# A change to a kernel

A Trainium2 kernel in Tile. Each change is traced through the code before it is run; then its result is given, and at the end why.

## The inputs

From the reference program:

~~~python
kernel_name = 'mk_prb_d2_jaxref_r4_4eaf77'
~~~

The reference program's inputs, by name, type and shape:

~~~text
L0_attn_x: float32 [8, 512, 256]
L0_attn_W_qkv: float32 [256, 768]
L0_attn_b_qkv: float32 [768]
L0_ffn_centroids: float32 [8, 256]
L0_ffn_ln_g: float32 [8, 256]
L0_ffn_ln_b: float32 [8, 256]
L0_ffn_w1: float32 [8, 1024, 256]
L0_ffn_b1: float32 [8, 1024]
L0_ffn_w2: float32 [8, 256, 1024]
L0_ffn_b2: float32 [8, 256]
L1_attn_Wqkv_w: float32 [768, 256]
L1_attn_Wqkv_b: float32 [768]
L1_attn_conv_w: float32 [256, 256, 3]
L1_attn_conv_b: float32 [256]
L1_attn_out_w: float32 [256, 256]
L1_attn_out_b: float32 [256]
L1_ffn_U1: float32 [256, 64]
L1_ffn_V1: float32 [64, 1024]
L1_ffn_b1: float32 [1024]
L1_ffn_U2: float32 [1024, 64]
L1_ffn_V2: float32 [64, 256]
L1_ffn_b2: float32 [256]
~~~

## The kernel

This version passes the check below. Parts that the changes do not touch are left out, as marked.

~~~python
from contextlib import ExitStack
import concourse.bass as bass
import concourse.tile as tile
from concourse import mybir
from concourse.bass import IndirectOffsetOnAxis
from concourse.masks import make_identity, make_upper_triangular
from concourse._compat import with_exitstack
F32 = mybir.dt.float32
BF16 = mybir.dt.bfloat16
I32 = mybir.dt.int32
AF = mybir.ActivationFunctionType
ALU = mybir.AluOpType
AX = mybir.AxisListType
ET = mybir.EngineType
PSUM = bass.MemoryType.PSUM
DRAM = bass.MemoryType.DRAM
P = 128
NB = 8
S = 512
D = 256
NC = S // P
NT = NB * NC
HG = 4
HD = 16
PH = 32
NE = 8
FF = 1024
NFC = FF // P
EPS = 1e-5
NEG = -1e30
TB = 256
NBLK = NB * S // TB + NE - 1
RANK = 64
STEPS = 8
LEAD = STEPS + 2
N_LATE = 4
MOE_PER_STEP = 2.5
LAG = 5
O_W1 = 0
O_W2 = O_W1 + 2 * FF
O_G = O_W2 + NFC * D
O_B = O_G + 2
O_B1 = O_B + 2
O_B2 = O_B1 + NFC
ROW = O_B2 + D
class At:
    def __init__(self, t):
        self.t = t
class Work:
    def __init__(self):
        self.due = []
        self.n = 0
        self.stream = iter(())
        self.gate = 0
        self.room = 0.0
    def add(self, earliest, deadline, cost, fn):
        self.due.append((deadline, self.n, earliest, cost, fn))
        self.n += 1
        self.due.sort(key=lambda d: d[:2])
    def before(self, t):
        while self.due and self.due[0][0] <= t:
            _, _, _, cost, fn = self.due.pop(0)
            self.room -= cost
            fn()
    def fill(self, t, per_step):
        self.room = min(self.room + per_step, 2 * per_step)
        while self.room > 0:
            ready = [d for d in self.due if d[2] <= t]
            if ready and ready[0][0] <= t + 4:
                d = ready[0]
            else:
                cost = next(self.stream, None) if self.gate <= t else None
                if isinstance(cost, At):
                    self.gate = cost.t
                    continue
                if cost is not None:
                    self.room -= cost
                    continue
                if not ready:
                    return
                d = ready[0]
            self.due.remove(d)
            self.room -= d[3]
            d[4]()
    def drain(self):
        while self.due:
            self.due.pop(0)[4]()
        for _ in self.stream:
            pass
@with_exitstack
def block_kernel(ctx: ExitStack, tc: tile.TileContext, x, a0_wqk, a0_bqk, a0_wv, a0_bv, cent, experts,
                 a1_wqk, a1_bqk, a1_wv, a1_bv, conv_w, conv_b, out_w, out_b, u1, v1, f_b1, u2, v2, f_b2, out):
    nc = tc.nc
    ctx.enter_context(tc.manual_schedule(engines={ET.PE, ET.DVE, ET.Activation, ET.Pool}))
    xr = x.rearrange("b (c p) d -> b p c d", p=P)
    outr = out.rearrange("b (c p) d -> b p c d", p=P)
    const = ctx.enter_context(tc.tile_pool(name="const", bufs=1))
    big = ctx.enter_context(tc.tile_pool(name="big", bufs=NB))
    work = ctx.enter_context(tc.tile_pool(name="work", bufs=2))
    small = ctx.enter_context(tc.tile_pool(name="small", bufs=4))
    ps_sc = ctx.enter_context(tc.tile_pool(name="ps_sc", bufs=1, space=PSUM))
    ps_av = ctx.enter_context(tc.tile_pool(name="ps_av", bufs=1, space=PSUM))
    ps_mm = ctx.enter_context(tc.tile_pool(name="ps_mm", bufs=3, space=PSUM))
    dram = ctx.enter_context(tc.tile_pool(name="dram", bufs=1, space=DRAM))
    acc = []
    for b in range(NB):
        a = big.tile([P, NC, D], F32, tag="acc", name=f"acc{b}")
        nc.sync.dma_start(out=a, in_=xr[b])
        acc.append(a)
    ident = const.tile([P, P], F32, name="ident")
    make_identity(nc, ident)
    ident_bf = const.tile([P, P], BF16, name="ident_bf")
    nc.vector.tensor_copy(ident_bf, ident)
    mask_t = const.tile([P, P], BF16, name="mask_t")
    nc.gpsimd.memset(mask_t, 0.0)
    nc.gpsimd.affine_select(
        out=mask_t, in_=mask_t, pattern=[[1, P]], compare_op=ALU.is_ge, fill=NEG, base=0, channel_multiplier=-1
    )
    cmask = const.tile([P, S], F32, name="cmask")
    nc.gpsimd.memset(cmask, 0.0)
    nc.gpsimd.affine_select(
        out=cmask[:, S - P :], in_=cmask[:, S - P :], pattern=[[-1, P]], compare_op=ALU.is_ge, fill=NEG, base=0,
        channel_multiplier=1,
    )
    vbuf = []
    def value_buffer(pool):
        v = pool.tile([P, NC, 16, PH], F32, name=f"v{len(vbuf)}")
        nc.gpsimd.memset(v, 0.0)
        nc.gpsimd.memset(v[:, :, :, HD : HD + 1], 1.0)
        vbuf.append(v)
    for _ in range(2):
        value_buffer(const)
    mbuf = []
    for i in range(2):
        m = const.tile([P, NC, 4, PH], F32, name=f"m{i}")
        nc.gpsimd.memset(m, 0.0)
        mbuf.append(m)
    def mm_tile(name):
        return ps_mm.tile([P, 512], F32, tag="mm", name=name)
    class Norms:
        def __init__(self, pool, bs, nm, twice):
            self.bs, self.nm, self.twice = bs, nm, twice
            n = len(bs) * NC
            self.mv = pool.tile([P, n, 2], F32, name=f"mv{nm}", bufs=1)
            self.rs = pool.tile([P, 2 if twice else 1, n], F32, name=f"rs{nm}", bufs=1)
            self.nm_t = pool.tile([P, n], F32, name=f"nm{nm}", bufs=1)
        def stats(self, i):
            src = acc[self.bs[i]]
            st = small.tile([P, NC, 6], F32, tag="st", name=f"st{self.nm}_{i}")
            for c in range(NC):
                nc.vector.bn_stats(st[:, c, :], src[:, c, :])
                nc.vector.bn_aggr(self.mv[:, i * NC + c, :], st[:, c, :])
        def close(self):
            rs = self.rs
            nc.vector.tensor_scalar(rs[:, 0, :], self.mv[:, :, 1], EPS, None, ALU.add)
            if self.twice:
                nc.vector.tensor_scalar(rs[:, 1, :], self.mv[:, :, 1], 1.0 + EPS, EPS * EPS, ALU.mult, ALU.add)
            nc.scalar.activation(rs, rs, AF.Sqrt)
            nc.vector.reciprocal(rs, rs)
            nc.vector.scalar_tensor_tensor(self.nm_t, self.mv[:, :, 0], -1.0, rs[:, 0, :], ALU.mult, ALU.mult)
        def norm(self, i, dst):
            for c in range(NC):
                n = i * NC + c
                nc.scalar.activation(
                    dst[:, c, :], acc[self.bs[i]][:, c, :], AF.Identity, bias=self.nm_t[:, n : n + 1],
                    scale=self.rs[:, 0, n : n + 1],
                )
    def to_features(src, dst, off, k, nm):
        ps = mm_tile(f"tf{nm}_{k}")
        for c in range(NC):
            nc.tensor.transpose(ps[:, c * P : (c + 1) * P], src[:, c, k * P : (k + 1) * P], ident)
        if k == 0:
            nc.vector.tensor_copy(dst[:, k, off : off + S], ps)
        else:
            nc.scalar.copy(dst[:, k, off : off + S], ps)
    def project(w, col, bias, src, dst, nm, eng):
        ps = mm_tile(f"pj{nm}")
        for k in range(2):
            nc.tensor.matmul(
                ps, lhsT=w[:, k, col : col + P], rhs=src[:, k, :], start=(k == 0), stop=(k == 1)
            )
        if eng == "v":
            nc.vector.tensor_scalar(dst, ps, bias, None, ALU.add)
        else:
            nc.scalar.activation(dst, ps, AF.Identity, bias=bias)
    def values(w, bias, src, dst, h, nm):
        ps = mm_tile(f"vl{nm}_{h}")
        for j in range(2):
            c = 2 * h + j
            for k in range(2):
                nc.tensor.matmul(
                    ps[:, j * D : (j + 1) * D],
                    lhsT=src[:, k, c * P : (c + 1) * P],
                    rhs=w[:, k, :],
                    start=(k == 0),
                    stop=(k == 1),
                )
        for j in range(2):
            nc.vector.tensor_tensor(
                dst[:, 2 * h + j, :, 0:HD],
                ps[:, j * D : (j + 1) * D].rearrange("p (h d) -> p h d", d=HD),
                bias.rearrange("p (h d) -> p h d", d=HD),
                ALU.add,
            )
    n_job = [0]
    class Job:
        def __init__(self, nm, causal, scale, v, g, done):
            self.nm, self.causal, self.scale, self.v, self.g, self.done = nm, causal, scale, v, g, done
            self.q = self.k = None
            self.m = mbuf[n_job[0] % 2]
            n_job[0] += 1
            self.e = {}
            self.av = None
            self.qcs = (0, 3, 2, 1) if causal else (0, 1, 2, 3)
        def scores(self, i):
            qc, pr = self.qcs[i // 2], i % 2
            nk = (qc + 1) * P if self.causal else S
            ps = ps_sc.tile([P, 2, S], F32, tag="mx", name=f"mx{self.nm}_{qc}_{pr}")
            mm = [
                lambda h=h: nc.tensor.matmul(
                    ps[:, h % 2, :nk],
                    lhsT=self.q[h * PH : (h + 1) * PH, qc * P : (qc + 1) * P],
                    rhs=self.k[h * PH : (h + 1) * PH, :nk],
                    start=True,
                    stop=True,
                )
                for h in (2 * pr, 2 * pr + 1)
            ]
            def after():
                if not self.causal:
                    nc.vector.tensor_reduce(
                        self.m[:, qc, 2 * pr : 2 * pr + 2, HD : HD + 1], ps[:, :, :nk], AX.X, ALU.max, negate=True
                    )
                    return
                for h in (2 * pr, 2 * pr + 1):
                    junk = l1.tile([P, S], BF16, tag="junk", name=f"jk{self.nm}_{qc}_{h}")
                    nc.vector.tensor_tensor_reduce(
                        out=junk[:, :nk], in0=ps[:, h % 2, :nk], in1=cmask[:, S - nk :], scale=1.0, scalar=-3e38,
                        op0=ALU.add, op1=ALU.max, accum_out=self.m[:, qc, h, HD : HD + 1],
                    )
            return mm, after
        def shift(self):
            ps = mm_tile(f"mt{self.nm}")
            for qc in range(NC):
                nc.tensor.transpose(
                    ps[:, qc * P : (qc + 1) * P], self.m[:, qc, :, :].rearrange("p h r -> p (h r)"), ident
                )
            nc.vector.tensor_tensor(self.q, self.q, ps, ALU.subtract if self.causal else ALU.add)
        def exps(self, i):
            kc, pr = i // 2, 1 - i % 2
            lo = kc * P if self.causal else 0
            ps = ps_sc.tile([P, 2, S], F32, tag="sc", name=f"sc{self.nm}_{kc}_{pr}")
            mm = [
                lambda h=h: nc.tensor.matmul(
                    ps[:, h % 2, lo:],
                    lhsT=self.k[h * PH : (h + 1) * PH, kc * P : (kc + 1) * P],
                    rhs=self.q[h * PH : (h + 1) * PH, lo:],
                    start=True,
                    stop=not self.causal,
                )
                for h in (2 * pr, 2 * pr + 1)
            ]
            def after():
                if self.causal:
                    for h in range(2):
                        nc.tensor.matmul(
                            ps[:, h, lo : lo + P], lhsT=ident_bf, rhs=mask_t, start=False, stop=True
                        )
                e = work.tile([P, 2, S], F32, tag="e", name=f"e{self.nm}_{kc}_{pr}", bufs=4)
                nc.scalar.activation(e[:, :, lo:], ps[:, :, lo:], AF.Exp, scale=self.scale)
                self.e[kc, pr] = e
            return mm, after
        def attend(self, kc):
            if kc == 0:
                self.av = ps_av.tile([P, S], F32, tag="av", name=f"av{self.nm}")
# ... lines 276 to 285 left out
    def run(jobs, work_of, per_step):
        total = STEPS * len(jobs) + LEAD + 2
        for t in range(total):
            work_of.t = t
            work_of.before(t)
            j, i = divmod(t, STEPS)
            mm, after = [], []
            if j < len(jobs):
                m, a = jobs[j].scores(i)
                mm += m
                after.append(a)
            j2, i2 = divmod(t - LEAD, STEPS)
            if 0 <= j2 < len(jobs):
                m, a = jobs[j2].exps(i2)
                mm += m
                after.append(a)
            for f in mm:
                f()
            for f in after:
                f()
            if i == 0 and 0 < j <= len(jobs):
                jobs[j - 1].shift()
            work_of.fill(t, per_step(t))
            j3, i3 = divmod(t - LEAD - 2, STEPS)
            if 0 <= j3 < len(jobs) and i3 % 2 == 0:
                jobs[j3].attend(i3 // 2)
                if i3 // 2 == NC - 1:
                    jobs[j3].done(jobs[j3], t)
        work_of.drain()
    def second_norm(bs, nm, pause):
        norms = Norms(mid, bs, nm, False)
        fgs = {}
        def gather(b):
            fgs[b] = mid.tile([P, NC, D], F32, tag="fg", name=f"fg{b}", bufs=2)
            for c in range(NC):
                t = b * NC + c
                nc.gpsimd.indirect_dma_start(
                    out=fgs[b][:, c, :],
                    out_offset=None,
                    in_=fs_d[:, :],
                    in_offset=IndirectOffsetOnAxis(ap=pos_i[:, t : t + 1], axis=0),
                )
# ... lines 328 to 339 left out
        for i in range(len(bs) + 1):
            if i < len(bs):
                b = bs[i]
                yns[b] = work.tile([P, NC, D], F32, tag="o", name=f"yn{b}")
                norms.norm(i, yns[b])
                nc.gpsimd.tensor_tensor(acc[b], acc[b], ob_sb.unsqueeze(1).to_broadcast([P, NC, D]), ALU.add)
            if i > 0:
                b = bs[i - 1]
                t = big.tile([P, 2, S], F32, tag="xT", name=f"yT{b}")
# ... lines 349 to 352 left out
    xT = []
    pos_i = const.tile([P, NT], I32, name="pos_i")
    alpha = const.tile([P, NT], F32, name="alpha")
    wrow_i = const.tile([P, NBLK], I32, name="wrow_i")
    hs_d = dram.tile([NBLK * TB, D], F32, name="hs_d")
    fs_d = dram.tile([NBLK * TB, D], F32, name="fs_d")
    xT1 = []
    mids = ExitStack()
    mid = mids.enter_context(tc.tile_pool(name="mid", bufs=1, side="right"))
    u1_sb = mid.tile([P, 2, 2, RANK], F32, name="u1_sb")
    v1_sb = mid.tile([P, FF], F32, name="v1_sb")
    v2_sb = mid.tile([P, D], F32, name="v2_sb")
    fb1_sb = mid.tile([P, NFC], F32, name="fb1_sb")
    u2_sb = mid.tile([P, NFC, RANK], F32, name="u2_sb")
    ob_sb = mid.tile([P, D], F32, name="ob_sb")
    def load_ffn():
        for i in range(2):
            r = slice(i * RANK, (i + 1) * RANK)
            nc.sync.dma_start(out=u1_sb[:, :, i, :], in_=u1)
            nc.sync.dma_start(out=v1_sb[r, :], in_=v1)
            nc.sync.dma_start(out=v2_sb[r, :], in_=v2)
        nc.sync.dma_start(out=fb1_sb, in_=f_b1)
        nc.sync.dma_start(out=u2_sb, in_=u2)
    with ExitStack() as l0:
        w0 = l0.enter_context(tc.tile_pool(name="w0", bufs=1))
        q0 = l0.enter_context(tc.tile_pool(name="q0", bufs=3))
        wqk0 = w0.tile([P, 2, 2 * HG * P], F32, name="wqk0")
        nc.scalar.dma_start(out=wqk0, in_=a0_wqk)
        bqk0 = w0.tile([P, 2 * HG], F32, name="bqk0")
        nc.scalar.dma_start(out=bqk0, in_=a0_bqk)
        wv0 = w0.tile([P, 2, D], F32, name="wv0")
        nc.scalar.dma_start(out=wv0, in_=a0_wv)
        bv0 = w0.tile([P, D], F32, name="bv0")
        nc.scalar.dma_start(out=bv0, in_=a0_bv)
        cent_sb = w0.tile([P, 2, NE], F32, name="cent_sb")
        nc.scalar.dma_start(out=cent_sb, in_=cent)
        later = ExitStack()
        pre = later.enter_context(tc.tile_pool(name="pre", bufs=1))
        aff = pre.tile([P, NT, NE], F32, name="aff")
        zeros = pre.tile([P, 2 * D], F32, name="zeros")
        nc.gpsimd.memset(zeros, 0.0)
        hs_z = hs_d.rearrange("(n p r) d -> n p (r d)", p=P, r=2)
        h0 = []
        def first_norm(norms, i):
            b = norms.bs[i]
            xn = work.tile([P, NC, D], F32, tag="o", name=f"xn{b}")
            norms.norm(i, xn)
            h = pre.tile([P, NC, D], F32, tag="h0", name=f"h0_{b}", bufs=NB)
# ... lines 401 to 409 left out
        def first_features(b, xn):
            t = big.tile([P, 2, S], F32, tag="xT", name=f"xT{b}")
            for k in range(2):
                to_features(xn, t, 0, k, f"a{b}")
            xT.append(t)
# ... lines 415 to 428 left out
        def pt(shape, name, tag=None, bufs=1):
            return pre.tile(shape, F32, name=name, tag=tag or name, bufs=bufs)
# ... lines 431 to 530 left out
        class Block:
            def __init__(self, moe, n):
                self.moe, self.n = moe, n
                self.w = moe.tile([P, ROW], F32, tag="w", name=f"w{n}")
                nc.gpsimd.indirect_dma_start(
                    out=self.w[:, :],
                    out_offset=None,
                    in_=experts,
                    in_offset=IndirectOffsetOnAxis(ap=wrow_i[:, n : n + 1], axis=0),
                )
                self.hs = moe.tile([P, TB // P, D], F32, tag="hs", name=f"hs{n}", bufs=1)
                nc.sync.dma_start(
                    out=self.hs, in_=hs_d[n * TB : (n + 1) * TB, :].rearrange("(j p) d -> p j d", p=P)
                )
            def features(self):
# ... lines 546 to 552 left out
                self.hsT = self.moe.tile([P, 2, TB], F32, tag="hsT", name=f"hsT{n}", bufs=1)
# ... lines 554 to 562 left out
            def hidden(self, f2):
                n, w = self.n, self.w
                if f2 == 0:
                    self.hT = self.moe.tile([P, NFC, TB], F32, tag="hT", name=f"hT{n}", bufs=1)
# ... lines 567 to 586 left out
            def output(self, q):
# ... lines 588 to 601 left out
                f = self.moe.tile([P, TB // P, D], F32, tag="f", name=f"f{n}", bufs=1)
# ... lines 603 to 611 left out
        def stream():
# ... lines 613 to 632 left out
            moe = later.enter_context(tc.tile_pool(name="moe", bufs=2, reuse_waits="tile"))
            load_ffn()
            nc.sync.dma_start(out=ob_sb, in_=out_b)
            fb2_sb = work.tile([P, D], F32, tag="og", name="fb2_sb")
# ... lines 637 to 656 left out
        todo = Work()
        def l0_done(job, t):
            tr = work.tile([P, 16, PH], F32, tag="av_sb", name=f"avt{job.nm}")
            nc.vector.transpose(tr, job.av.rearrange("p (a s) -> p s a", s=16))
            rec = small.tile([P, 16, 1], F32, tag="rec", name=f"rec{job.nm}")
            nc.vector.reciprocal(rec, tr[:, :, HD : HD + 1])
            o = work.tile([P, D], F32, tag="og", name=f"og{job.nm}")
            nc.vector.tensor_tensor(
                o.rearrange("p (s d) -> p s d", d=HD), tr[:, :, 0:HD], rec.to_broadcast([P, 16, HD]), ALU.mult
            )
            a = acc[job.b][:, job.g, :]
            nc.gpsimd.tensor_tensor(a, a, o, ALU.add)
        jobs = []
        for b in range(NB):
            for g in range(HG):
                job = Job(f"0_{b}_{g}", False, 1.0, vbuf[b % 2], g, l0_done)
                job.b = b
                jobs.append(job)
        def l0_project(job, which):
            nm = job.nm
            if which == 0:
                job.q = q0.tile([P, S], F32, tag="qT", name=f"q{nm}")
                project(wqk0, job.g * P, bqk0[:, job.g : job.g + 1], xT[job.b], job.q, f"q{nm}", "v")
            else:
                c = HG + job.g
                job.k = q0.tile([P, S], F32, tag="kT", name=f"k{nm}")
                project(wqk0, c * P, bqk0[:, c : c + 1], xT[job.b], job.k, f"k{nm}", "s")
        for i, job in enumerate(jobs):
            t0 = STEPS * i
            for which in range(2):
                todo.add(t0 - 6, t0 - 2 + which, 1.75, lambda job=job, which=which: l0_project(job, which))
            if job.g == 0:
                for h in range(2):
                    todo.add(
                        t0, t0 + LEAD + h, 1.75,
                        lambda job=job, h=h: values(wv0, bv0, xT[job.b], job.v, h, f"0_{job.b}"),
                    )
        norms = Norms(pre, (0,), "a", True)
        norms.stats(0)
        norms.close()
        first_features(0, first_norm(norms, 0))
        todo.stream = stream()
        run(jobs, todo, lambda t: MOE_PER_STEP)
        later.close()
    w1p = ctx.enter_context(tc.tile_pool(name="w1p", bufs=1, reuse_waits="tile"))
    def load(shape, src, name):
        t = w1p.tile(shape, F32, name=name)
        nc.sync.dma_start(out=t, in_=src)
        return t
    bqk1 = load([P, 2 * HG], a1_bqk, "bqk1")
    wqk1 = load([P, 2, 2 * HG * P], a1_wqk, "wqk1")
    wv1 = load([P, 2, D], a1_wv, "wv1")
    bv1 = load([P, D], a1_bv, "bv1")
    cw_sb = load([P, 2, 3, HG * P], conv_w, "cw_sb")
    cb_sb = load([P, HG], conv_b, "cb_sb")
    ow_sb = load([P, 2, D], out_w, "ow_sb")
    with tc.tile_pool(name="ffn", bufs=1, side="right", reuse_waits="tile") as ffn:
        def ffn_in(b):
            ps = mm_tile(f"fp{b}")
            for k in range(2):
                nc.tensor.matmul(
                    ps, lhsT=u1_sb[:, k, :, :].rearrange("p i r -> p (i r)"), rhs=xT1[b][:, k, :],
                    start=(k == 0), stop=(k == 1),
                )
            pT = ffn.tile([P, S], F32, tag="pT", name=f"pT{b}", bufs=2)
            nc.vector.tensor_copy(pT, ps)
            return pT
        def ffn_hidden(b, c2, pT):
            ps = ps_sc.tile([P, 2, S], F32, tag=("mx", "sc")[c2 % 2], name=f"fh{b}_{c2}")
# ... lines 726 to 730 left out
            hT = ffn.tile([P, 2, S], F32, tag="hT", name=f"gT{b}_{c2}", bufs=3)
# ... lines 732 to 737 left out
        def ffn_rank(pq, c2, hT):
            for i in range(2):
                nc.tensor.matmul(
                    pq[i * RANK : (i + 1) * RANK, :], lhsT=u2_sb[:, 2 * c2 + i, :], rhs=hT[:, i, :],
                    start=(c2 == 0), stop=(c2 == NFC // 2 - 1),
                )
        def ffn_out(b, pq):
            qT = ffn.tile([P, S], F32, tag="qT", name=f"fqT{b}", bufs=2)
            nc.vector.tensor_copy(qT, pq)
            for h in range(2):
                ps = mm_tile(f"fy{b}_{h}")
                for j in range(2):
                    c = 2 * h + j
                    nc.tensor.matmul(
                        ps[:, j * D : (j + 1) * D], lhsT=qT[:, c * P : (c + 1) * P], rhs=v2_sb, start=True, stop=True
                    )
                a = acc[b][:, 2 * h : 2 * h + 2, :].rearrange("p c d -> p (c d)")
                nc.vector.tensor_tensor(a, a, ps, ALU.add)
# ... lines 756 to 760 left out
        pq = None
        out_of = None
        for n, (b, c2) in enumerate(pairs):
            next(late, None)
            if c2 == 1 and b + 1 < NB:
                pTs[b + 1] = ffn_in(b + 1)
            if n + 1 < len(pairs):
                nb, nc2 = pairs[n + 1]
                ahead.append((nb, nc2, ffn_hidden(nb, nc2, pTs[nb])))
            _, _, hT = ahead.pop(0)
            if c2 == 0:
                pq = ps_av.tile([P, S], F32, tag="av", name=f"fq{b}")
            ffn_rank(pq, c2, hT)
            if c2 == NFC // 2 - 1:
                ffn_out(b, pq)
    mids.close()
    l1 = ctx.enter_context(tc.tile_pool(name="l1", bufs=2, reuse_waits="tile"))
    q1 = ctx.enter_context(tc.tile_pool(name="q1", bufs=3, reuse_waits="tile"))
    ctxT = []
    for i in range(2):
        t = l1.tile([P, 2, S + 2], F32, tag=f"ctxT{i}", name=f"ctxT{i}", bufs=1)
        nc.gpsimd.memset(t[:, :, 0:1], 0.0)
        nc.gpsimd.memset(t[:, :, S + 1 : S + 2], 0.0)
        ctxT.append(t)
    value_buffer(l1)
    o1 = {}
    todo1 = Work()
    def l1_project(job, which):
        b, g, nm = job.b, job.g, job.nm
        if which == 0:
            job.q = q1.tile([P, S], F32, tag="qT", name=f"q{nm}")
            project(wqk1, g * P, bqk1[:, g : g + 1], xT1[b], job.q, f"q{nm}", "v")
        else:
            job.k = q1.tile([P, S], F32, tag="kT", name=f"k{nm}", bufs=LAG + 4)
            project(wqk1, (HG + g) * P, bqk1[:, HG + g : HG + g + 1], xT1[b], job.k, f"k{nm}", "s")
    def convolve(job, k):
        b, g, nm = job.b, job.g, job.nm
        if k == 0:
            job.ps = mm_tile(f"cv{nm}")
        for tap in range(3):
            nc.tensor.matmul(
                job.ps,
                lhsT=cw_sb[:, k, tap, g * P : (g + 1) * P],
                rhs=ctxT[b % 2][:, k, tap : tap + S],
                start=(k == 0 and tap == 0),
                stop=(k == 1 and tap == 2),
            )
        if k == 1:
            job.q = q1.tile([P, S], F32, tag="qT", name=f"q{nm}")
            nc.vector.tensor_scalar(job.q, job.ps, cb_sb[:, g : g + 1], None, ALU.add)
            job.k = job.first.k
    def to_tokens(job, av_sb):
        ps = mm_tile(f"ot{job.nm}")
        for qc in range(NC):
            nc.tensor.transpose(ps[:, qc * P : (qc + 1) * P], av_sb[:, qc * P : (qc + 1) * P], ident)
        pv = ps.rearrange("p (c h r) -> p c h r", h=4, r=PH)
        rec = small.tile([P, NC, 4, 1], F32, tag="rec", name=f"rec{job.nm}")
        nc.vector.reciprocal(rec, pv[:, :, :, HD : HD + 1])
        nc.vector.tensor_tensor(
            job.o[:, :, 64 * job.g : 64 * job.g + 64].rearrange("p c (h d) -> p c h d", d=HD),
            pv[:, :, :, 0:HD],
            rec.to_broadcast([P, NC, 4, HD]),
            ALU.mult,
        )
    def l1_done(job, t):
        if job.g == 0:
            o1[job.key, job.b] = work.tile([P, NC, D], F32, tag="o", name=f"o{job.nm}")
        job.o = o1[job.key, job.b]
        av_sb = work.tile([P, S], F32, tag="av_sb", name=f"avs{job.nm}")
# ... lines 830 to 838 left out
        cT = l1.tile([P, 2, S], F32, tag="cT", name=f"cT{b}", bufs=1)
        res = l1.tile([P, NC, D], F32, tag="res", name=f"res{b}", bufs=1)
        for k in range(2):
            todo1.add(t + 2, t + 3, 0.5, lambda k=k: to_features(o, cT, 0, k, f"e{b}"))
        def project_out(h):
            ps = mm_tile(f"op{b}_{h}")
            for j in range(2):
                c = 2 * h + j
                for k in range(2):
                    nc.tensor.matmul(
                        ps[:, j * D : (j + 1) * D],
                        lhsT=cT[:, k, c * P : (c + 1) * P],
                        rhs=ow_sb[:, k, :],
                        start=(k == 0),
                        stop=(k == 1),
                    )
            nc.vector.tensor_tensor(
                res[:, 2 * h : 2 * h + 2, :].rearrange("p c d -> p (c d)"),
                acc[b][:, 2 * h : 2 * h + 2, :].rearrange("p c d -> p (c d)"),
                ps,
                ALU.add,
            )
            if h == 1:
                nc.sync.dma_start(out=outr[b], in_=res)
        for h in range(2):
            todo1.add(t + 4, t + 8 + h, 1.75, lambda h=h: project_out(h))
    firsts, jobs = [], []
    def l1_job(key, n):
        b, g = divmod(n, HG)
        job = Job(f"{key}_{b}_{g}", True, 0.25, vbuf[b % 3], g, l1_done)
        job.b, job.key = b, key
        t0 = STEPS * len(jobs)
        jobs.append(job)
        if key == 1:
            firsts.append(job)
            for which in range(2):
                todo1.add(t0 - 6, t0 - 2 + which, 1.75, lambda which=which: l1_project(job, which))
            if g == 0:
                for h in range(2):
                    todo1.add(
                        t0, t0 + LEAD + h, 1.75, lambda h=h: values(wv1, bv1, xT1[b], job.v, h, f"1_{b}")
                    )
        else:
            job.first = firsts[n]
            ready = STEPS * jobs.index(firsts[b * HG + HG - 1]) + LEAD + STEPS + 3
            for k in range(2):
                todo1.add(max(t0 - 6, ready), t0 - 3 + k, 2.6, lambda k=k: convolve(job, k))
    for n in range(NB * HG + LAG):
        if n < NB * HG:
            l1_job(1, n)
        if n >= LAG:
            l1_job(2, n - LAG)
    run(jobs, todo1, lambda t: 0.9)
def _heads(a, np):
    out = np.zeros((*a.shape[:-1], 16, PH), a.dtype)
    out[..., :HD] = a.reshape(*a.shape[:-1], 16, HD)
    return out.reshape(*a.shape[:-1], 16 * PH)
def _rows(a):
    return a.reshape(2, P, -1).transpose(1, 0, 2)
def _layout(i, np):
    def qkv(w, b):
        kb = _heads(b[D : 2 * D], np).reshape(16, PH)
        kb[:, HD] = 1
        wqk = np.concatenate([_heads(w[:, :D], np), _heads(w[:, D : 2 * D], np)], axis=1)
        bqk = np.concatenate([_heads(b[:D], np).reshape(HG, P), kb.reshape(HG, P)], axis=0)
        return _rows(wqk), bqk.T, _rows(w[:, 2 * D :]), wide(b[2 * D :])
    def wide(a):
        return np.broadcast_to(a[None, :], (P, a.shape[0]))
    g = {k: np.asarray(v) for k, v in i.items()}
    a0 = qkv(g["L0_attn_W_qkv"], g["L0_attn_b_qkv"])
    a1 = qkv(g["L1_attn_Wqkv_w"].T, g["L1_attn_Wqkv_b"])
    def per_part(a):
        return a.reshape(NE, -1, P).transpose(0, 2, 1)
    experts = np.concatenate(
        [
            g["L0_ffn_w1"].reshape(NE, FF, 2, P).transpose(0, 3, 2, 1).reshape(NE, P, 2 * FF),
            g["L0_ffn_w2"].reshape(NE, D, NFC, P).transpose(0, 3, 2, 1).reshape(NE, P, NFC * D),
            per_part(g["L0_ffn_ln_g"]),
            per_part(g["L0_ffn_ln_b"]),
            per_part(g["L0_ffn_b1"]),
            np.broadcast_to(g["L0_ffn_b2"][:, None, :], (NE, P, D)),
        ],
        axis=2,
    ).reshape(NE * P, ROW)
    conv = _heads(g["L1_attn_conv_w"].transpose(1, 2, 0), np)
    conv = conv.reshape(2, P, 3, HG * P).transpose(1, 0, 2, 3)
    return {
        "x": g["L0_attn_x"],
        "a0_wqk": a0[0], "a0_bqk": a0[1], "a0_wv": a0[2], "a0_bv": a0[3],
        "cent": _rows(g["L0_ffn_centroids"].T),
        "experts": experts,
        "a1_wqk": a1[0], "a1_bqk": a1[1], "a1_wv": a1[2], "a1_bv": a1[3],
        "conv_w": conv,
        "conv_b": _heads(g["L1_attn_conv_b"], np).reshape(HG, P).T,
        "out_w": _rows(g["L1_attn_out_w"].T),
        "out_b": wide(g["L1_attn_out_b"]),
        "u1": _rows(g["L1_ffn_U1"]),
        "v1": g["L1_ffn_V1"],
        "f_b1": g["L1_ffn_b1"].reshape(NFC, P).T,
        "u2": g["L1_ffn_U2"].reshape(NFC, P, RANK).transpose(1, 0, 2),
        "v2": g["L1_ffn_V2"],
        "f_b2": wide(g["L1_ffn_b2"]),
    }
def kernel(**inputs):
    import numpy as np
    import concourse.bacc as bacc
    from concourse.bass_utils import run_bass_kernel_spmd as run
    nc = bacc.Bacc("TRN2", target_bir_lowering=False, num_devices=1)
    arrays, args = {}, []
    for name, a in _layout(inputs, np).items():
        a = np.ascontiguousarray(a)
        arrays[f"in_{name}"] = a
        args.append(nc.dram_tensor(f"in_{name}", a.shape, mybir.dt.from_np(a.dtype), kind="ExternalInput").ap())
    args.append(nc.dram_tensor("out_0", (NB, S, D), F32, kind="ExternalOutput").ap())
# ... lines 953 to 957 left out
~~~

## The check

Each version is built for the chip and then run in the instruction-level simulator with its race detector on. The run must end, and the outputs must be finite and agree with the reference within bounds. A version can fail by a data race, a semaphore race, a deadlock, NaN or inf, wrong values, a read of memory that it has not written, or a refusal by the build. The simulator fills memory that was never written with NaN and refuses most reads of bytes that still belong to an earlier tile. Tile gives a tile its slot at its first write; tiles of one tag take their slots in the order in which the code first writes them, while other ready work may be reordered; a deadlock over slots is found when the kernel is built. The race detector takes semaphore waits and drains, with what follows from them, as order. Queue order serves between TensorE's matmuls and transposes, except in the row-tile case below; on another engine it does not order a compute instruction's write after an earlier compute instruction's read, whatever the distance. It also counts as data races, when nothing orders them, two engines on one PSUM bank and 32-partition quadrant, reads included; two matmuls from different row tiles of one tiling mode into one bank and quadrant; and two Pool instructions in which different Q7 cores both read or both write the same 16 partitions, the cores being counted from each operand's start partition. A wait on an engine's compute instruction covers its earlier compute instructions. Most reads of SBUF or PSUM bytes last written under another tensor's name are refused, padding included.

## Change 1, to the kernel above

~~~diff
--- before.py
+++ after.py
@@ -32,7 +32,7 @@
 NBLK = NB * S // TB + NE - 1
 RANK = 64
 STEPS = 8
-LEAD = STEPS + 2
+LEAD = STEPS + 4
 N_LATE = 4
 MOE_PER_STEP = 2.5
 LAG = 5
@@ -91,7 +91,7 @@
 def block_kernel(ctx: ExitStack, tc: tile.TileContext, x, a0_wqk, a0_bqk, a0_wv, a0_bv, cent, experts,
                  a1_wqk, a1_bqk, a1_wv, a1_bv, conv_w, conv_b, out_w, out_b, u1, v1, f_b1, u2, v2, f_b2, out):
     nc = tc.nc
-    ctx.enter_context(tc.manual_schedule(engines={ET.PE, ET.DVE, ET.Activation, ET.Pool}))
+    ctx.enter_context(tc.manual_schedule(engines={ET.PE, ET.DVE, ET.Activation, ET.Pool, ET.SP}))
     xr = x.rearrange("b (c p) d -> b p c d", p=P)
     outr = out.rearrange("b (c p) d -> b p c d", p=P)
     const = ctx.enter_context(tc.tile_pool(name="const", bufs=1))
@@ -116,25 +116,14 @@
     nc.gpsimd.affine_select(
         out=mask_t, in_=mask_t, pattern=[[1, P]], compare_op=ALU.is_ge, fill=NEG, base=0, channel_multiplier=-1
     )
-    cmask = const.tile([P, S], F32, name="cmask")
-    nc.gpsimd.memset(cmask, 0.0)
-    nc.gpsimd.affine_select(
-        out=cmask[:, S - P :], in_=cmask[:, S - P :], pattern=[[-1, P]], compare_op=ALU.is_ge, fill=NEG, base=0,
-        channel_multiplier=1,
-    )
     vbuf = []
     def value_buffer(pool):
-        v = pool.tile([P, NC, 16, PH], F32, name=f"v{len(vbuf)}")
+        v = pool.tile([P, NC, 16, PH], F32, name=f"v{len(vbuf)}", bufs=1)
         nc.gpsimd.memset(v, 0.0)
         nc.gpsimd.memset(v[:, :, :, HD : HD + 1], 1.0)
         vbuf.append(v)
     for _ in range(2):
         value_buffer(const)
-    mbuf = []
-    for i in range(2):
-        m = const.tile([P, NC, 4, PH], F32, name=f"m{i}")
-        nc.gpsimd.memset(m, 0.0)
-        mbuf.append(m)
     def mm_tile(name):
         return ps_mm.tile([P, 512], F32, tag="mm", name=name)
     class Norms:
@@ -173,16 +162,29 @@
             nc.vector.tensor_copy(dst[:, k, off : off + S], ps)
         else:
             nc.scalar.copy(dst[:, k, off : off + S], ps)
-    def project(w, col, bias, src, dst, nm, eng):
+    def key_buffers(pool, n, sign, nm):
+        ks = []
+        for i in range(n):
+            k = pool.tile([P, S], F32, name=f"{nm}{i}", bufs=1)
+            nc.vector.memset(k, sign)
+            ks.append(k)
+        return ks
+    def spread(src, dst, half):
+        for h in range(4):
+            r = half * 64 + h * HD
+            nc.sync.dma_start(out=dst[h * PH : h * PH + HD, :], in_=src[r : r + HD, :])
+    def project(w, col, bias, src, pool, nm, eng, nst=1):
         ps = mm_tile(f"pj{nm}")
         for k in range(2):
             nc.tensor.matmul(
                 ps, lhsT=w[:, k, col : col + P], rhs=src[:, k, :], start=(k == 0), stop=(k == 1)
             )
+        st = pool.tile([P, S], F32, tag=f"st{eng}", name=f"st{nm}", bufs=nst)
         if eng == "v":
-            nc.vector.tensor_scalar(dst, ps, bias, None, ALU.add)
+            nc.vector.tensor_scalar(st, ps, bias, None, ALU.add)
         else:
-            nc.scalar.activation(dst, ps, AF.Identity, bias=bias)
+            nc.scalar.activation(st, ps, AF.Identity, bias=bias)
+        return st
     def values(w, bias, src, dst, h, nm):
         ps = mm_tile(f"vl{nm}_{h}")
         for j in range(2):
@@ -202,25 +204,25 @@
                 bias.rearrange("p (h d) -> p h d", d=HD),
                 ALU.add,
             )
-    n_job = [0]
     class Job:
         def __init__(self, nm, causal, scale, v, g, done):
             self.nm, self.causal, self.scale, self.v, self.g, self.done = nm, causal, scale, v, g, done
             self.q = self.k = None
-            self.m = mbuf[n_job[0] % 2]
-            n_job[0] += 1
+            self.m = None
             self.e = {}
             self.av = None
-            self.qcs = (0, 3, 2, 1) if causal else (0, 1, 2, 3)
+            self.qcs = (1, 0, 3, 2) if causal else (0, 1, 2, 3)
         def scores(self, i):
             qc, pr = self.qcs[i // 2], i % 2
             nk = (qc + 1) * P if self.causal else S
+            if i == 0:
+                self.m = small.tile([P, NC, 4, 1], F32, tag="m", name=f"m{self.nm}")
             ps = ps_sc.tile([P, 2, S], F32, tag="mx", name=f"mx{self.nm}_{qc}_{pr}")
             mm = [
                 lambda h=h: nc.tensor.matmul(
                     ps[:, h % 2, :nk],
-                    lhsT=self.q[h * PH : (h + 1) * PH, qc * P : (qc + 1) * P],
-                    rhs=self.k[h * PH : (h + 1) * PH, :nk],
+                    lhsT=self.q[h * PH : h * PH + HD, qc * P : (qc + 1) * P],
+                    rhs=self.k[h * PH : h * PH + HD, :nk],
                     start=True,
                     stop=True,
                 )
@@ -229,23 +231,23 @@
             def after():
                 if not self.causal:
                     nc.vector.tensor_reduce(
-                        self.m[:, qc, 2 * pr : 2 * pr + 2, HD : HD + 1], ps[:, :, :nk], AX.X, ALU.max, negate=True
+                        self.m[:, qc, 2 * pr : 2 * pr + 2, :], ps[:, :, :nk], AX.X, ALU.max, negate=True
                     )
                     return
                 for h in (2 * pr, 2 * pr + 1):
                     junk = l1.tile([P, S], BF16, tag="junk", name=f"jk{self.nm}_{qc}_{h}")
                     nc.vector.tensor_tensor_reduce(
                         out=junk[:, :nk], in0=ps[:, h % 2, :nk], in1=cmask[:, S - nk :], scale=1.0, scalar=-3e38,
-                        op0=ALU.add, op1=ALU.max, accum_out=self.m[:, qc, h, HD : HD + 1],
+                        op0=ALU.add, op1=ALU.max, accum_out=self.m[:, qc, h, :],
                     )
             return mm, after
         def shift(self):
             ps = mm_tile(f"mt{self.nm}")
-            for qc in range(NC):
-                nc.tensor.transpose(
-                    ps[:, qc * P : (qc + 1) * P], self.m[:, qc, :, :].rearrange("p h r -> p (h r)"), ident
-                )
-            nc.vector.tensor_tensor(self.q, self.q, ps, ALU.subtract if self.causal else ALU.add)
+            nc.tensor.transpose(ps[0 : 4 * NC, 0:P], self.m.rearrange("p c h o -> p (c h o)"), ident)
+            mT = small.tile([4 * NC, P], F32, tag="mT", name=f"mT{self.nm}")
+            nc.vector.tensor_copy(mT, ps[0 : 4 * NC, 0:P])
+            for c in range(NC):
+                nc.sync.dma_start(out=self.q[HD:P:PH, c * P : (c + 1) * P], in_=mT[4 * c : 4 * c + 4, :])
         def exps(self, i):
             kc, pr = i // 2, 1 - i % 2
             lo = kc * P if self.causal else 0
@@ -253,8 +255,8 @@
             mm = [
                 lambda h=h: nc.tensor.matmul(
                     ps[:, h % 2, lo:],
-                    lhsT=self.k[h * PH : (h + 1) * PH, kc * P : (kc + 1) * P],
-                    rhs=self.q[h * PH : (h + 1) * PH, lo:],
+                    lhsT=self.k[h * PH : h * PH + HD + 1, kc * P : (kc + 1) * P],
+                    rhs=self.q[h * PH : h * PH + HD + 1, lo:],
                     start=True,
                     stop=not self.causal,
                 )
@@ -303,7 +305,7 @@
                 f()
             for f in after:
                 f()
-            if i == 0 and 0 < j <= len(jobs):
+            if i == 1 and 0 < j <= len(jobs):
                 jobs[j - 1].shift()
             work_of.fill(t, per_step(t))
             j3, i3 = divmod(t - LEAD - 2, STEPS)
@@ -375,10 +377,11 @@
         nc.sync.dma_start(out=u2_sb, in_=u2)
     with ExitStack() as l0:
         w0 = l0.enter_context(tc.tile_pool(name="w0", bufs=1))
-        q0 = l0.enter_context(tc.tile_pool(name="q0", bufs=3))
-        wqk0 = w0.tile([P, 2, 2 * HG * P], F32, name="wqk0")
+        q0 = l0.enter_context(tc.tile_pool(name="q0", bufs=4))
+        wqk0 = w0.tile([P, 2, 2 * D], F32, name="wqk0")
         nc.scalar.dma_start(out=wqk0, in_=a0_wqk)
-        bqk0 = w0.tile([P, 2 * HG], F32, name="bqk0")
+        bqk0 = w0.tile([P, 4], F32, name="bqk0")
+        kbuf0 = key_buffers(w0, 4, 1.0, "k0_")
         nc.scalar.dma_start(out=bqk0, in_=a0_bqk)
         wv0 = w0.tile([P, 2, D], F32, name="wv0")
         nc.scalar.dma_start(out=wv0, in_=a0_wv)
@@ -672,19 +675,26 @@
                 job = Job(f"0_{b}_{g}", False, 1.0, vbuf[b % 2], g, l0_done)
                 job.b = b
                 jobs.append(job)
-        def l0_project(job, which):
-            nm = job.nm
-            if which == 0:
-                job.q = q0.tile([P, S], F32, tag="qT", name=f"q{nm}")
-                project(wqk0, job.g * P, bqk0[:, job.g : job.g + 1], xT[job.b], job.q, f"q{nm}", "v")
-            else:
-                c = HG + job.g
-                job.k = q0.tile([P, S], F32, tag="kT", name=f"k{nm}")
-                project(wqk0, c * P, bqk0[:, c : c + 1], xT[job.b], job.k, f"k{nm}", "s")
+        def l0_project(i, which):
+            b, g = divmod(i, HG)
+            c = 2 * which + g // 2
+            nm = f"{'qk'[which]}0_{i}"
+            st = project(wqk0, c * P, bqk0[:, c : c + 1], xT[b], q0, nm, "vs"[which])
+            def place(n):
+                job = jobs[i + n]
+                if which == 0:
+                    job.q = q0.tile([P, S], F32, tag="qT", name=f"q{job.nm}")
+                else:
+                    job.k = kbuf0[(i + n) % 4]
+                spread(st, (job.q, job.k)[which], n)
+            place(0)
+            t = STEPS * (i + 1) - 6
+            todo.add(t, t, 0.0, lambda: place(1))
         for i, job in enumerate(jobs):
             t0 = STEPS * i
-            for which in range(2):
-                todo.add(t0 - 6, t0 - 2 + which, 1.75, lambda job=job, which=which: l0_project(job, which))
+            if i % 2 == 0:
+                for which in range(2):
+                    todo.add(t0 - 7, t0 - 4 + which, 1.75, lambda i=i, which=which: l0_project(i, which))
             if job.g == 0:
                 for h in range(2):
                     todo.add(
@@ -703,12 +713,12 @@
         t = w1p.tile(shape, F32, name=name)
         nc.sync.dma_start(out=t, in_=src)
         return t
-    bqk1 = load([P, 2 * HG], a1_bqk, "bqk1")
-    wqk1 = load([P, 2, 2 * HG * P], a1_wqk, "wqk1")
+    bqk1 = load([P, 4], a1_bqk, "bqk1")
+    wqk1 = load([P, 2, 2 * D], a1_wqk, "wqk1")
     wv1 = load([P, 2, D], a1_wv, "wv1")
     bv1 = load([P, D], a1_bv, "bv1")
-    cw_sb = load([P, 2, 3, HG * P], conv_w, "cw_sb")
-    cb_sb = load([P, HG], conv_b, "cb_sb")
+    cw_sb = load([P, 2, 3, D], conv_w, "cw_sb")
+    cb_sb = load([P, 2], conv_b, "cb_sb")
     ow_sb = load([P, 2, D], out_w, "ow_sb")
     with tc.tile_pool(name="ffn", bufs=1, side="right", reuse_waits="tile") as ffn:
         def ffn_in(b):
@@ -775,40 +785,64 @@
                 ffn_out(b, pq)
     mids.close()
     l1 = ctx.enter_context(tc.tile_pool(name="l1", bufs=2, reuse_waits="tile"))
-    q1 = ctx.enter_context(tc.tile_pool(name="q1", bufs=3, reuse_waits="tile"))
+    q1 = ctx.enter_context(tc.tile_pool(name="q1", bufs=5, reuse_waits="tile"))
     ctxT = []
     for i in range(2):
         t = l1.tile([P, 2, S + 2], F32, tag=f"ctxT{i}", name=f"ctxT{i}", bufs=1)
         nc.gpsimd.memset(t[:, :, 0:1], 0.0)
         nc.gpsimd.memset(t[:, :, S + 1 : S + 2], 0.0)
         ctxT.append(t)
+    cmask = l1.tile([P, S], F32, name="cmask", bufs=1)
+    nc.gpsimd.memset(cmask, 0.0)
+    nc.gpsimd.affine_select(
+        out=cmask[:, S - P :], in_=cmask[:, S - P :], pattern=[[-1, P]], compare_op=ALU.is_ge, fill=NEG, base=0,
+        channel_multiplier=1,
+    )
     value_buffer(l1)
     o1 = {}
     todo1 = Work()
-    def l1_project(job, which):
-        b, g, nm = job.b, job.g, job.nm
-        if which == 0:
-            job.q = q1.tile([P, S], F32, tag="qT", name=f"q{nm}")
-            project(wqk1, g * P, bqk1[:, g : g + 1], xT1[b], job.q, f"q{nm}", "v")
-        else:
-            job.k = q1.tile([P, S], F32, tag="kT", name=f"k{nm}", bufs=LAG + 4)
-            project(wqk1, (HG + g) * P, bqk1[:, HG + g : HG + g + 1], xT1[b], job.k, f"k{nm}", "s")
-    def convolve(job, k):
-        b, g, nm = job.b, job.g, job.nm
+    kbuf1 = key_buffers(l1, LAG + 6, -1.0, "k1_")
+    def l1_project(n, which):
+        b, g = divmod(n, HG)
+        c = 2 * which + g // 2
+        nm = f"{'qk'[which]}1_{n}"
+        st = project(wqk1, c * P, bqk1[:, c : c + 1], xT1[b], q1, nm, "vs"[which], 2)
+        def place(i):
+            job = firsts[n + i]
+            if which == 0:
+                job.q = q1.tile([P, S], F32, tag="qT", name=f"q{job.nm}")
+            else:
+                job.k = kbuf1[(n + i) % len(kbuf1)]
+            spread(st, (job.q, job.k)[which], i)
+        place(0)
+        t = firsts[n + 1].t0 - 6
+        todo1.add(t, t, 0.0, lambda: place(1))
+    cv = {}
+    def convolve(n, k):
+        b, g = divmod(n, HG)
+        c = g // 2
         if k == 0:
-            job.ps = mm_tile(f"cv{nm}")
+            cv[n] = mm_tile(f"cv{n}")
         for tap in range(3):
             nc.tensor.matmul(
-                job.ps,
-                lhsT=cw_sb[:, k, tap, g * P : (g + 1) * P],
+                cv[n],
+                lhsT=cw_sb[:, k, tap, c * P : (c + 1) * P],
                 rhs=ctxT[b % 2][:, k, tap : tap + S],
                 start=(k == 0 and tap == 0),
                 stop=(k == 1 and tap == 2),
             )
-        if k == 1:
-            job.q = q1.tile([P, S], F32, tag="qT", name=f"q{nm}")
-            nc.vector.tensor_scalar(job.q, job.ps, cb_sb[:, g : g + 1], None, ALU.add)
-            job.k = job.first.k
+        if k == 0:
+            return
+        st = q1.tile([P, S], F32, tag="stc", name=f"stc{n}", bufs=2)
+        nc.vector.tensor_scalar(st, cv.pop(n), cb_sb[:, c : c + 1], None, ALU.add)
+        def place(i):
+            job = seconds[n + i]
+            job.q = q1.tile([P, S], F32, tag="qT", name=f"q{job.nm}")
+            job.k = firsts[n + i].k
+            spread(st, job.q, i)
+        place(0)
+        t = seconds[n + 1].t0 - 6
+        todo1.add(t, t, 0.0, lambda: place(1))
     def to_tokens(job, av_sb):
         ps = mm_tile(f"ot{job.nm}")
         for qc in range(NC):
@@ -862,46 +896,40 @@
                 nc.sync.dma_start(out=outr[b], in_=res)
         for h in range(2):
             todo1.add(t + 4, t + 8 + h, 1.75, lambda h=h: project_out(h))
-    firsts, jobs = [], []
+    firsts, seconds, jobs = [], [], []
     def l1_job(key, n):
         b, g = divmod(n, HG)
         job = Job(f"{key}_{b}_{g}", True, 0.25, vbuf[b % 3], g, l1_done)
         job.b, job.key = b, key
-        t0 = STEPS * len(jobs)
+        job.t0 = t0 = STEPS * len(jobs)
         jobs.append(job)
         if key == 1:
             firsts.append(job)
-            for which in range(2):
-                todo1.add(t0 - 6, t0 - 2 + which, 1.75, lambda which=which: l1_project(job, which))
+            if n % 2 == 0:
+                for which in range(2):
+                    todo1.add(t0 - 7, t0 - 4 + which, 1.75, lambda which=which: l1_project(n, which))
             if g == 0:
                 for h in range(2):
                     todo1.add(
                         t0, t0 + LEAD + h, 1.75, lambda h=h: values(wv1, bv1, xT1[b], job.v, h, f"1_{b}")
                     )
         else:
-            job.first = firsts[n]
+            seconds.append(job)
             ready = STEPS * jobs.index(firsts[b * HG + HG - 1]) + LEAD + STEPS + 3
-            for k in range(2):
-                todo1.add(max(t0 - 6, ready), t0 - 3 + k, 2.6, lambda k=k: convolve(job, k))
+            if n % 2 == 0:
+                for k in range(2):
+                    todo1.add(max(t0 - 8, ready), t0 - 5 + k, 2.6, lambda k=k: convolve(n, k))
     for n in range(NB * HG + LAG):
         if n < NB * HG:
             l1_job(1, n)
         if n >= LAG:
             l1_job(2, n - LAG)
     run(jobs, todo1, lambda t: 0.9)
-def _heads(a, np):
-    out = np.zeros((*a.shape[:-1], 16, PH), a.dtype)
-    out[..., :HD] = a.reshape(*a.shape[:-1], 16, HD)
-    return out.reshape(*a.shape[:-1], 16 * PH)
 def _rows(a):
     return a.reshape(2, P, -1).transpose(1, 0, 2)
 def _layout(i, np):
     def qkv(w, b):
-        kb = _heads(b[D : 2 * D], np).reshape(16, PH)
-        kb[:, HD] = 1
-        wqk = np.concatenate([_heads(w[:, :D], np), _heads(w[:, D : 2 * D], np)], axis=1)
-        bqk = np.concatenate([_heads(b[:D], np).reshape(HG, P), kb.reshape(HG, P)], axis=0)
-        return _rows(wqk), bqk.T, _rows(w[:, 2 * D :]), wide(b[2 * D :])
+        return _rows(w[:, : 2 * D]), b[: 2 * D].reshape(4, P).T, _rows(w[:, 2 * D :]), wide(b[2 * D :])
     def wide(a):
         return np.broadcast_to(a[None, :], (P, a.shape[0]))
     g = {k: np.asarray(v) for k, v in i.items()}
@@ -920,8 +948,7 @@
         ],
         axis=2,
     ).reshape(NE * P, ROW)
-    conv = _heads(g["L1_attn_conv_w"].transpose(1, 2, 0), np)
-    conv = conv.reshape(2, P, 3, HG * P).transpose(1, 0, 2, 3)
+    conv = g["L1_attn_conv_w"].transpose(1, 2, 0).reshape(2, P, 3, D).transpose(1, 0, 2, 3)
     return {
         "x": g["L0_attn_x"],
         "a0_wqk": a0[0], "a0_bqk": a0[1], "a0_wv": a0[2], "a0_bv": a0[3],
@@ -929,7 +956,7 @@
         "experts": experts,
         "a1_wqk": a1[0], "a1_bqk": a1[1], "a1_wv": a1[2], "a1_bv": a1[3],
         "conv_w": conv,
-        "conv_b": _heads(g["L1_attn_conv_b"], np).reshape(HG, P).T,
+        "conv_b": g["L1_attn_conv_b"].reshape(2, P).T,
         "out_w": _rows(g["L1_attn_out_w"].T),
         "out_b": wide(g["L1_attn_out_b"]),
         "u1": _rows(g["L1_ffn_U1"]),
~~~

### Trace

1. The diff in order.
- `LEAD` goes from 10 to 12, moving exps, attend and done relative to scores.
- SP joins the manual schedule, so sync DMAs keep written order.
- `cmask` moves from const to l1. `mbuf` goes. Value buffers get `bufs=1`.
- `key_buffers` and `spread` are new. `project` now writes a staging tile `st{eng}` and returns it.
- `Job.m` becomes a `small` tile [128,4,4,1]. `qcs` is reordered for causal jobs.
- Scores contract 16 rows and exps 17. `shift` makes one transpose, a copy to `mT` and four DMAs into row HD of each head of q.
- `shift` moves from i == 0 to i == 1.
- Layer 0: q0 has 4 buffers, `kbuf0` 4 keys, weights are packed, projections go in pairs.
- Layer 1: q1 has 5 buffers, `kbuf1` 11 keys, staging `stv`, `sts`, `stc` two each, convolutions go in pairs with window `t0 - 8`, deadlines `t0 - 5 + k`.
- Host layout drops `_heads`.

2. Shift arithmetic. `m` flattens to columns 4c+h, so the transpose gives row 4c+h in `ps[0:16, 0:128]`. `mT[4 * c : 4 * c + 4, :]` goes to q partitions 16, 48, 80, 112, columns of chunk c. Layer 0 stores the negated max and its key row is 1.0; layer 1 stores the max and its key row is -1.0. Both give score minus max. All 16 columns of `m` are written in steps 0 to 7 of the job, before `shift` at step 9. The signs and the order agree.

3. Are all 17 rows of q and k written before exps? `spread` writes rows 32h..32h+15 of each head; row 32h+16 of k comes from the `key_buffers` memset; row 32h+16 of q comes from `shift` at t0+9. Exps start at t0+12. The scores read only `h * PH : h * PH + HD`, so row 16 is not needed earlier. Rows 17 to 31 of q are never read. This closes.

4. Operand legality. The lhsT and rhs start at partitions 0, 32, 64, 96 with K of 16 or 17, which are row tile starts named by the Trainium skill's TensorE page. The two heads of a step write `ps[:, h % 2, ...]`; each [512] F32 row is 2 KiB, so different row tiles go to different banks. The DMAs move SBUF to SBUF with partitions in dim 0. No PSUM operand reaches a DMA, since `mT` is copied first by VectorE.

5. Layer 0 slots. Job i places its q from t0-7 and last reads it in exps at t0+19. Job i+4 reuses the slot and `kbuf0[(i + n) % 4]` from t0+25. The staging tile of pair i is read last by `place(1)` at t0+2; the next pair begins at t0+9. At i=0 the deadlines -4 and -3 fire in `before(0)`, and `place(1)` is due at t=2, before job 1 scores at t=8. At the last pair, i=30, `place(1)` indexes job 31. No cycle of slots appears, and SP's order follows the program's.

6. Layer 1 keys. Jobs are numbered 1_0..1_4 as 0..4, then 1_n as 2n-5 and 2_m as 6+2m while firsts last. Key m is last read by 2_m's exps at 8(6+2m)+19 = 16m+67. Key m+11 is placed from 8(2m+17)-7 = 16m+129. Eleven buffers hold.

7. Does a convolution see its context? `Work.before` pops whatever satisfies `self.due[0][0] <= t`; it tests the deadline and never the earliest time. So a deadline below `ready` overrides `ready`. For 2_0 the index is 6 and t0 = 48. firsts[3] has index 3, so `ready` = 24 + 12 + 8 + 3 = 47. The deadlines `t0 - 5 + k` are 43 and 44. With the old constants `ready` was 24+10+8+3 = 45 and the deadlines 45 and 46, so the old code met its window.

8. When does 1_0_3 finish? `done` is called when t - 14 = 24 + 6, at t = 44, and at the end of that step, after `before(44)` and after `fill`. The final attend of that job is issued in the same step. Its output, columns `64 * job.g` with g=3 of `job.o`, is filled through `to_tokens` only after `done`. Features for k=1 of `ctxT[0]`, model columns 128 to 255, need groups 2 and 3. The lines in `l1_done` that schedule the feature copy are left out, but they cannot run before `done` is called.

9. The read. `before(43)` runs `convolve(0, 0)` and `before(44)` runs `convolve(0, 1)`, before `done` in that step. The latter takes `rhs=ctxT[b % 2][:, k, tap : tap + S]` with b=0, k=1: columns 0..511, 1..512, 2..513. The printed writers of `ctxT[0]` at that point are the memsets of columns 0 and 513. No earlier batch uses this buffer, since b=0 is the first. Columns 1 to 512 of k=1 therefore hold memory never written, or bytes of an earlier tile in the reused l1 region.

10. Could `fill` have delayed it? No: `fill` can only run a task earlier, and only from t = 47, by which time `before` has removed both. Could Tile reorder the matmul after the later write? PE is in manual order, and dependencies follow trace order, so the later write becomes a write after this read. Nothing closes it.

11. Other batches. For b=1, 1_7 is index 9, `ready` = 72+23 = 95, while 2_4 has t0 = 112 and deadline 107. For b=7, 1_31 is index 57, `ready` 479, and 2_28 is index 60 with t0 = 480 and deadlines 475, 476. There the deadline again precedes the job 1_31 done at 456+6+14 = 476, so the same fault recurs with stale context of batch 5. It comes later than the first.

12. Weighing. Layer 0, the shift and the slots close on printed lines. The certain fault is the convolution of batch 0, which reads `ctxT[0]` columns 1..512 before any write under that name, on every schedule. The simulator should refuse that read, ahead of the NaN or wrong values that would follow from it.

Verdict before the run: it reads memory that it has not written, or goes out of bounds (chance of passing: 4 in 100).

### Result

The version read memory that it had not written, or went out of bounds.

~~~text
RuntimeError: Attempt to read data for sbuf tensor ctxT0_6893 (id: 794) accessed memory that's potentially conflicting with
  - cent_sb_150 (line 390, id: 36)
  - stq0_30_5765 (line 182, id: 652)
~~~

## Trying a fix

Steps 7 to 9, with step 11 for batch 7, found this fault: the refused name `ctxT0_6893` is `ctxT[0]`, and `cent_sb_150` and `stq0_30_5765` are earlier tenants of its unwritten bytes. The deadlines must follow `ready` yet stay within `t0`; this keeps `LEAD` and `LAG`.

~~~diff
--- before.py
+++ after.py
@@ -919,5 +919,7 @@
             if n % 2 == 0:
                 for k in range(2):
-                    todo1.add(max(t0 - 8, ready), t0 - 5 + k, 2.6, lambda k=k: convolve(n, k))
+                    todo1.add(
+                        max(t0 - 8, ready), max(t0 - 5 + k, ready + 1), 2.6, lambda k=k: convolve(n, k)
+                    )
     for n in range(NB * HG + LAG):
         if n < NB * HG:
~~~

Batch 0 gets deadlines 48 and 48, batch 7 gets 480 and 480, both equal to `t0`; `before` still precedes the scores, and insertion order keeps k=0 first. Other batches keep their deadlines. The features are likely due three steps after `done`, at 47 and 479, so they precede the convolutions. The risk is a later left-out deadline, which would still lose, or a layer 1 fault that the refusal hid. The slot counts of q, keys and staging still hold. Chance of passing: 85 in 100.

The patched version passed the check.

The run confirms that a convolution due after `ready` has its context; the patched version was not run on a chip. The patch cures the fault by placing the writes first. It gives up the lead of the deadlines before the scores for the first pair of batches 0 and 7: deadlines 43, 44 and 475, 476 become 48 and 480. Batch 7's share was not run alone. The feature copies' times, 47 and 479, are a guess at left-out lines, marked "likely".

## Why change 1 failed

The deciding rule comes from the code: `before` pops on `self.due[0][0] <= t`, the deadline alone, so the earliest time in `max(t0 - 8, ready)` protects nothing once the deadline comes first. Before the change the longer gap did: `done` fell at 42 and the deadlines at 45 and 46. A chip would be harmed too: the matmul precedes the context's write in the program, so the convolution takes leftover bytes (not run).

The trace in hindsight. Steps 7 to 9 decided it, and they hold. For the refused read, the result settles step 9's open alternative: the bytes belonged to earlier tiles. The message does not say which half was read. Left-out lines of `l1_done` hide when the context's `k=0` half is written, and step 8 rested only on what cannot precede `done`.

Step 11's second case, batch 7, was never reached by the failing run, which stopped at a read of `ctxT0`. The patched version moves that deadline as well, so the pass does not show what the case would have done alone.

To carry over. When a change lengthens a pipeline lead or advances deadlines in a hand-written scheduler, recompute for every batch, and with most care for the first and last, where the interleaving changes, the producer's finishing step against the consumer's deadline, and check whether the scheduler enforces the earliest time when the deadline falls before it.
